# A change to a kernel

A Trainium2 kernel in Tile for eight cores. Each change is traced through the code before it is run; then its result is given, and at the end why.

## The inputs

From the reference program:

~~~python
kernel_name = 'mk_seq_postln_d1_jaxref_r8_7f67aa'
~~~

The reference program's inputs, by name, type and shape, before any split over the cores:

~~~text
L0_attn_X: bfloat16 [1, 1024, 256]
L0_attn_W_in: bfloat16 [768, 256]
L0_attn_b_in: bfloat16 [768]
L0_attn_W_out: bfloat16 [256, 256]
L0_attn_b_out: bfloat16 [256]
L0_ffn_gate_w: bfloat16 [256, 8]
L0_ffn_fc1_w: bfloat16 [8, 256, 256]
L0_ffn_fc1_b: bfloat16 [8, 256]
L0_ffn_fc2_w: bfloat16 [8, 256, 256]
L0_ffn_fc2_b: bfloat16 [8, 256]
L0_ffn_alpha: bfloat16 [8]
~~~

## The kernel

This version passes the check below.

~~~python
import numpy as np
import ml_dtypes
import concourse.bass as bass
from concourse import mybir
from concourse.replica_groups import PhysicalAddress, get_dma_mask_from_physical, logical_to_physical_core_id
BF = mybir.dt.bfloat16
F32 = mybir.dt.float32
U32 = mybir.dt.uint32
ALU = mybir.AluOpType
ACTF = mybir.ActivationFunctionType
AX = mybir.AxisListType
GROUPS = [list(range(8))]
T, D, E = 128, 256, 8
def input_shard_spec():
    return {"L0_attn_X": (None, ("core_a", "core_b", "hbm"), None)}
def _rope_tables():
    rot = 128
    inv = 1.0 / 10000.0 ** (np.arange(0, rot, 2, dtype=np.float64) / rot)
    ang = np.repeat(np.arange(1024, dtype=np.float64)[:, None] * inv[None, :], 2, axis=1)
    sign = np.where(np.arange(rot) % 2 == 0, -1.0, 1.0)
    cos, sin = np.cos(ang), np.sin(ang) * sign
    tab = np.zeros((8, 128, 4, 128))
    for r in range(8):
        rows = slice(r * 128, (r + 1) * 128)
        tab[r, :, 0], tab[r, :, 1] = sin[rows], cos[rows]
        tab[r, :, 2], tab[r, :, 3] = sin[rows].T, cos[rows].T
    return tab.astype(ml_dtypes.bfloat16)
def _selector():
    return np.repeat(np.eye(16), 128, axis=1).astype(ml_dtypes.bfloat16)
def kernel(tc, ins, outs):
    nc = tc.nc
    with tc.sbuf_pool(name="sb", bufs=1) as sb, tc.psum_pool(name="ps", bufs=1) as pp, tc.manual_schedule():
        _body(tc, nc, ins, outs[0], sb, pp)
def _body(tc, nc, ins, out, sb, pp):
    x = ins["L0_attn_X"]
    w_in, w_out = ins["L0_attn_W_in"], ins["L0_attn_W_out"]
    tab_d = nc.inline_tensor(_rope_tables(), name="rope_tab")
    sel_d = nc.inline_tensor(_selector(), name="sel_tab")
    mm = nc.tensor.matmul
    act = nc.scalar.activation
    ve, gp, sp, sc = nc.vector, nc.gpsimd, nc.sync, nc.scalar
    def st(shape, dt, name):
        return sb.tile(shape, dt, name=name)
    def bank(i, name):
        return pp.tile([128, 512], F32, name=name, tag="b%d" % i, bufs=1)
    def pair(shape, name):
        return [st(shape, BF, "%s%d" % (name, k)) for k in range(2)]
    xs = st([128, D], BF, "xs")
    wk = st([128, 2, 256], BF, "wk")
    wv = st([128, 2, 256], BF, "wv")
    wq = st([128, 2, 256], BF, "wq")
    wo = st([128, 2, 256], BF, "wo")
    tab = st([128, 4, 128], BF, "tab")
    brow = st([128, 896], BF, "brow")
    bocol = st([128, 2], BF, "bocol")
    gw = st([128, 2, 8], BF, "gw")
    alp = st([128, 8], BF, "alp")
    b1 = st([16, 128], BF, "b1")
    b1c = st([128, 4], BF, "b1c")
    b1x = st([128, 4, 128], BF, "b1x")
    b2 = st([128, 256], BF, "b2")
    sel = st([16, 2048], BF, "sel")
    w1 = [st([128, 2, 2, 256], BF, "w1_%d" % j) for j in range(4)]
    w2 = [st([128, 2, 2, 256], BF, "w2_%d" % j) for j in range(4)]
    both = st([128, 256], BF, "both")
    swp, idn = both[:, 0:128], both[:, 128:256]
    cen = st([128, 2, 256], BF, "cen")
    ones = st([128, 128], BF, "ones")
    iota8 = st([128, 8], F32, "iota8")
    zero = st([128, 128], BF, "zero")
    dummy = st([128, 1], F32, "dummy")
    ya = st([128, 7, 256], BF, "ya")
    eps = st([128, 1], F32, "eps")
    sp.dma_start(out=wk[:], in_=w_in[256:512].rearrange("(j p) d -> p j d", p=128))
    sp.dma_start(out=xs[:], in_=x[0])
    pid = sc.partition_id()
    sp.dma_start(out=wv[:], in_=w_in[512:768].rearrange("(j p) d -> p j d", p=128))
    sp.dma_start(out=wq[:], in_=w_in[0:256].rearrange("(j p) d -> p j d", p=128))
    sc.dma_start(out=tab[:], in_=tab_d[bass.ds(pid, 1)].rearrange("o p a f -> (o p) a f"))
    sp.dma_start(out=wo[:], in_=w_out[:, :].rearrange("(j p) d -> p j d", p=128))
    def load_w1(j):
        return sp.dma_start(out=w1[j][:], in_=ins["L0_ffn_fc1_w"][2 * j:2 * j + 2].rearrange("e (k p) i -> p e k i", p=128))
    def load_w2(j):
        return sp.dma_start(out=w2[j][:], in_=ins["L0_ffn_fc2_w"][2 * j:2 * j + 2].rearrange("e (k p) i -> p e k i", p=128))
    sp.dma_start(out=gw[:], in_=ins["L0_ffn_gate_w"].rearrange("(k p) e -> p k e", p=128))
    load_w1(0)
    sp.dma_start(out=alp[:], in_=ins["L0_ffn_alpha"].rearrange("(o e) -> o e", o=1).broadcast_to([128, 8]))
    load_w1(1)
    sp.dma_start(out=b1[:], in_=ins["L0_ffn_fc1_b"].rearrange("e (h p) -> (e h) p", p=128))
    sp.dma_start(out=b1c[:], in_=ins["L0_ffn_fc1_b"][0:2].rearrange("e (h p) -> p (e h)", p=128))
    load_w1(2)
    ve.memset(zero[:], 0.0)
    ve.memset(brow[:], 0.0)
    ve.memset(eps[:], 1e-5)
    ve.memset(ones[:], 1.0)
    act(dummy[:], eps[:], ACTF.Sqrt)
    gp.dma_start(out=brow[0:1, 0:768], in_=ins["L0_attn_b_in"].rearrange("(o e) -> o e", o=1))
    gp.affine_select(out=idn, in_=zero[:], compare_op=ALU.not_equal, fill=1.0, base=0, pattern=[[-1, 128]], channel_multiplier=1)
    ve.memset(ya[:, 0:4, :], 0.0)
    idn2 = idn.rearrange("p (i c) -> p i c", c=2)
    swp2 = swp.rearrange("p (i c) -> p i c", c=2)
    ve.tensor_copy(swp2[:, :, 0:1], idn2[:, :, 1:2])
    ve.tensor_copy(swp2[:, :, 1:2], idn2[:, :, 0:1])
    ve.memset(ya[:, 4:7, :], 0.0)
    gp.memset(cen[:], -1.0 / 256)
    gp.dma_start(out=bocol[:], in_=ins["L0_attn_b_out"].rearrange("(j p) -> p j", p=128))
    gp.dma_start(out=sel[:], in_=sel_d[:, :])
    gp.tensor_tensor(cen[:, 0, 0:128], cen[:, 0, 0:128], idn, op=ALU.add)
    gp.tensor_tensor(cen[:, 1, 128:256], cen[:, 1, 128:256], idn, op=ALU.add)
    bq2 = brow[0:1, 0:128].rearrange("o (i c) -> o i c", c=2)
    bqs2 = brow[0:1, 768:896].rearrange("o (i c) -> o i c", c=2)
    gp.tensor_copy(bqs2[:, :, 0:1], bq2[:, :, 1:2])
    gp.tensor_copy(bqs2[:, :, 1:2], bq2[:, :, 0:1])
    tot = pp.tile([128, 1024], F32, name="tot", tag="tot", bufs=1)
    acc = tot[:, 384:640]
    def warm(n, cols=128):
        for _ in range(n):
            mm(tot[:, 0:cols], zero[:, 0:128], zero[:, 0:cols], start=True, stop=True)
    kT, xT, vT = pair([128, 256], "kT"), pair([128, 128], "xT"), pair([128, 256], "vT")
    warm(18)
    pkT = [bank(k, "pkT%d" % k) for k in range(2)]
    for k in range(2):
        for j in range(2):
            mm(pkT[k][:, j * 128:(j + 1) * 128], wk[:, j, k * 128:(k + 1) * 128], idn, start=True, stop=True)
    ve.tensor_copy(kT[0][:], pkT[0][:, 0:256])
    sc.copy(kT[1][:], pkT[1][:, 0:256])
    pxT = [bank(2 + k, "pxT%d" % k) for k in range(2)]
    for k in range(2):
        mm(pxT[k][:, 0:128], xs[:, k * 128:(k + 1) * 128], idn, start=True, stop=True)
    ve.tensor_copy(xT[0][:], pxT[0][:, 0:128])
    sc.copy(xT[1][:], pxT[1][:, 0:128])
    pk = tot[:, 640:896]
    mm(pk[:, 0:256], ones[:], brow[:, 256:512], start=True, stop=False)
    a_loc = st([128, 2], F32, "a_loc")
    a_all = st([128, 8, 2], F32, "a_all")
    a_sum = st([128, 2], F32, "a_sum")
    exchange = tc.collective(replica_groups=GROUPS, shared_outs=[a_all[:]], sems=1)
    cc = exchange.__enter__()
    bof = st([128, 2], F32, "bof")
    gp.tensor_copy(bof[:], bocol[:])
    x2 = pair([128, 128], "x2T")
    for k in range(2):
        gp.tensor_scalar(x2[k][:], xT[k][:], 2.0, bof[:, k:k + 1], op0=ALU.mult, op1=ALU.add)
    gp.memset(b2[:], 0.0)
    for e in range(E):
        gp.memset(iota8[:, e:e + 1], float(e))
    pvT = [bank(4 + k, "pvT%d" % k) for k in range(2)]
    for k in range(2):
        for j in range(2):
            mm(pvT[k][:, j * 128:(j + 1) * 128], wv[:, j, k * 128:(k + 1) * 128], idn, start=True, stop=True)
    ve.tensor_copy(vT[0][:], pvT[0][:, 0:256])
    sc.copy(vT[1][:], pvT[1][:, 0:256])
    pv = bank(2, "pv")
    for k in range(2):
        mm(pk[:, 0:256], xT[k][:], kT[k][:], start=False, stop=(k == 1))
    mm(pv[:, 0:256], ones[:], brow[:, 512:768], start=True, stop=False)
    for k in range(2):
        mm(pv[:, 0:256], xT[k][:], vT[k][:], start=False, stop=(k == 1))
    ksq = st([128, 256], F32, "ksq")
    n2 = st([128, 1], F32, "n2")
    nrm = st([128, 1], F32, "nrm")
    nrm2 = st([128, 1], F32, "nrm2")
    rnb = st([128, 1], BF, "rnb")
    g = st([128, 2, 128], BF, "g")
    pr = st([128, 2, 128], BF, "pr")
    pr2 = st([128, 128], BF, "pr2")
    vs = st([128, 256], BF, "vs")
    act(ksq[:], pk[:, 0:256], ACTF.Square, accum_out=n2[:])
    act(nrm[:], n2[:], ACTF.Sqrt)
    sc.copy(vs[:], pv[:, 0:256])
    sin2 = tab[:, 0, :].rearrange("p (i c) -> p i c", c=2)
    k2v = pk[:, 0:128].rearrange("p (i c) -> p i c", c=2)
    g2v = g[:, 0, :].rearrange("p (i c) -> p i c", c=2)
    ve.tensor_tensor(g[:, 1, :], pk[:, 0:128], tab[:, 1, :], op=ALU.mult)
    for c in range(2):
        ve.tensor_tensor(g2v[:, :, c:c + 1], k2v[:, :, 1 - c:2 - c], sin2[:, :, c:c + 1], op=ALU.mult)
    ve.tensor_scalar(nrm2[:], nrm[:], 1e-12, None, op0=ALU.max)
    with nc.allow_low_precision(reason="matmul operand"):
        ve.reciprocal(rnb[:], nrm2[:])
    ve.tensor_tensor(pr[:], g[:], vs[:, None, 0:128].to_broadcast([128, 2, 128]), op=ALU.mult)
    ve.tensor_tensor(pr2[:], pk[:, 128:256], vs[:, 128:256], op=ALU.mult)
    qT, woT = pair([128, 384], "qT"), pair([128, 256], "woT")
    pqT = [bank(k, "pqT%d" % k) for k in range(2)]
    for k in range(2):
        mm(pqT[k][:, 0:256], wq[:, 0, k * 128:(k + 1) * 128], both[:], start=True, stop=True)
        mm(pqT[k][:, 256:384], wq[:, 1, k * 128:(k + 1) * 128], idn, start=True, stop=True)
    pwo = [bank(3 + k, "pwo%d" % k) for k in range(2)]
    for k in range(2):
        for j in range(2):
            mm(pwo[k][:, 0:256], wo[:, j, k * 128:(k + 1) * 128], cen[:, j, :], start=(j == 0), stop=(j == 1))
    pa = bank(5, "pa")
    mm(pa[:, 0:1], pr[:, 0, :], rnb[:], start=True, stop=False)
    mm(pa[:, 0:1], pr[:, 1, :], rnb[:], start=False, stop=True)
    mm(pa[:, 1:2], pr2[:], rnb[:], start=True, stop=True)
    a_cp = ve.tensor_copy(a_loc[:], pa[:, 0:2])
    (recv,) = cc.sems
    n = cc.remote_dma_broadcast_einops(a_all[:], a_loc[:], remote_sem=recv, repeat="R p f -> S p R f")
    cc.wait_inc(recv, n, acquire=[a_all[:]])
    exchange.__exit__(None, None, None)
    gp.tensor_copy(b1x[:], b1c[:, :, None].to_broadcast([128, 4, 128]))
    late = [lambda: load_w1(3)] + [lambda j=j: load_w2(j) for j in (1, 2, 0, 3)]
    late.append(lambda: sp.dma_start(out=b2[0:8, :], in_=ins["L0_ffn_fc2_b"][:, :]))
    for load in late:
        d = load()
        tc.add_manual_dep(d.ins, a_cp.ins.name, mybir.DependencyInfo(mybir.DependencyClass.Sync, mybir.DependencyReason.DATA), reason="keep the queues free for the exchange")
    sc.copy(qT[0][:], pqT[0][:, 0:384])
    sc.copy(qT[1][:], pqT[1][:, 0:384])
    sc.copy(woT[0][:], pwo[0][:, 0:256])
    sc.copy(woT[1][:], pwo[1][:, 0:256])
    cgw = st([128, 2, 8], BF, "cgw")
    w2g = st([128, 2, 8], BF, "w2g")
    ah = st([128, 8], F32, "ah")
    pcg, pwg = bank(2, "pcg"), bank(0, "pwg")
    for o in range(2):
        for j in range(2):
            mm(pcg[:, o * 8:(o + 1) * 8], cen[:, j, o * 128:(o + 1) * 128], gw[:, j, :], start=(j == 0), stop=(j == 1))
    ve.tensor_copy(cgw[:].rearrange("p a f -> p (a f)"), pcg[:, 0:16])
    ve.tensor_scalar(ah[:], alp[:], 0.5, None, op0=ALU.mult)
    pq = bank(1, "pq")
    pq1 = bank(3, "pq1")
    for c in range(3):
        o = pq[:, c * 128:(c + 1) * 128] if c < 2 else pq1[:, 0:128]
        b = (768, 0, 128)[c]
        mm(o, brow[:, b:b + 128], ones[:], start=True, stop=False)
        for k in range(2):
            mm(o, qT[k][:, c * 128:(c + 1) * 128], xT[k][:], start=False, stop=(k == 1))
    for k in range(2):
        for j in range(2):
            mm(pwg[:, k * 8:(k + 1) * 8], wo[:, j, k * 128:(k + 1) * 128], cgw[:, j, :], start=(j == 0), stop=(j == 1))
    qg = st([128, 2, 128], BF, "qg")
    qr = [st([128, 128], BF, "qr%d" % k) for k in range(2)]
    yT = [st([128, 128], BF, "yT%d" % k) for k in range(2)]
    ve.tensor_tensor(qg[:].rearrange("p a f -> p (a f)"), pq[:, 0:256], tab[:, 2:4, :].rearrange("p a f -> p (a f)"), op=ALU.mult)
    sc.copy(qr[1][:], pq1[:, 0:128])
    sc.copy(w2g[:].rearrange("p a f -> p (a f)"), pwg[:, 0:16])
    pre, pg = tot[:, 640:896], bank(2, "pg")
    hs = {}
    def prefill(j, b):
        h = hs[j] = bank(b, "h%d" % j)
        mm(h[:], b1[:], sel[:, j * 512:(j + 1) * 512], start=True, stop=True)
    pt = bank(1, "pt")
    def add_pt(lhs, rhs, first=False):
        for o in range(2):
            mm(pt[:, o * 128:(o + 1) * 128], lhs[:, o * 128:(o + 1) * 128], rhs, start=first and o == 0, stop=True, skip_group_check=True)
    for k in range(2):
        mm(pre[:, 0:256], x2[k][:], cen[:, k, :], start=(k == 0), stop=False)
    for k in range(2):
        mm(pg[:, 0:8], x2[k][:], cgw[:, k, :], start=(k == 0), stop=False)
    prefill(1, 4)
    for k in range(2):
        add_pt(cen[:, k, :], x2[k][:], first=k == 0)
    ve.reduce_sum(a_sum[:], a_all[:].rearrange("p r f -> p f r"), axis=AX.X)
    ve.tensor_tensor(qr[0][:], qg[:, 0, :], qg[:, 1, :], op=ALU.add)
    ve.tensor_scalar(yT[1][:], qr[1][:], a_sum[:, 1:2], None, op0=ALU.mult)
    ve.tensor_scalar(yT[0][:], qr[0][:], a_sum[:, 0:1], None, op0=ALU.mult)
    for k in (1, 0):
        mm(pre[:, 0:256], yT[k][:], woT[k][:], start=False, stop=(k == 0))
    for k in (1, 0):
        add_pt(woT[k][:], yT[k][:])
    for k in range(2):
        mm(pg[:, 0:8], yT[k][:], w2g[:, k, :], start=False, stop=(k == 1))
    prefill(2, 3)
    sq = st([128, 256], F32, "sq")
    var = st([128, 1], F32, "var")
    sd = st([128, 1], F32, "sd")
    rs = st([128, 1], F32, "rs")
    ptb = pair([128, 128], "ptb")
    lg = st([128, 8], F32, "lg")
    rsc = st([128, 128], BF, "rsc")
    h0s = st([128, 4, 128], BF, "h0s")
    h0b = st([128, 4, 128], BF, "h0b")
    rsb = st([128, 1], BF, "rsb")
    m8 = st([128, 8], F32, "m8")
    mi = st([128, 8], U32, "mi")
    nm = st([128, 1], F32, "nm")
    ld = st([128, 8], F32, "ld")
    th = st([128, 8], F32, "th")
    k1 = st([128, 8], F32, "k1")
    k2 = st([128, 8], F32, "k2")
    ka = st([128, 8], F32, "ka")
    cmb = st([128, 128], BF, "cmb")
    cT = st([128, 128], BF, "cT")
    act(sq[:], pre[:, 0:256], ACTF.Square, accum_out=var[:])
    act(sd[:], var[:], ACTF.Sqrt, scale=1.0 / 256, bias=eps[:])
    act(dummy[:], eps[:], ACTF.Gelu)
    ve.memset(cmb[:], 0.0)
    ve.tensor_copy(ptb[0][:], pt[:, 0:128])
    ve.tensor_copy(lg[:], pg[:, 0:8])
    ve.tensor_copy(ptb[1][:], pt[:, 128:256])
    with nc.allow_low_precision(reason="matmul operand"):
        ve.reciprocal(rsb[:], sd[:])
    ve.max(m8[:], lg[:])
    ve.reciprocal(rs[:], sd[:])
    ve.max_index(mi[:], m8[:], lg[:])
    ve.tensor_scalar(nm[:], m8[:, 0:1], m8[:, 1:2], 0.5, op0=ALU.add, op1=ALU.mult)
    h0 = bank(5, "h0")
    def fc1_0(k, gs):
        for g_ in gs:
            mm(h0[:, g_ * 128:(g_ + 1) * 128], w1[0][:, g_ // 2, k, (g_ % 2) * 128:(g_ % 2) * 128 + 128], ptb[k][:],
               start=(k == 0 and g_ == 0), stop=True, skip_group_check=True)
    fc1_0(0, range(4))
    fc1_0(1, (0, 1))
    pr_ = bank(2, "prs")
    mm(pr_[:, 0:128], rsb[:].to_broadcast([128, 128]), idn, start=True, stop=True)
    fc1_0(1, (2, 3))
    prefill(3, 0)
    x1T = pair([128, 128], "x1T")
    for k in range(2):
        ve.tensor_tensor(x1T[k][:], pr_[:, 0:128], ptb[k][:], op=ALU.mult)
    gp.tensor_scalar(k1[:], iota8[:], mi[:, 0:1], None, op0=ALU.is_equal)
    gp.tensor_scalar(k2[:], iota8[:], mi[:, 1:2], None, op0=ALU.is_equal)
    gp.tensor_tensor(k2[:], k2[:], k1[:], op=ALU.add)
    gp.tensor_tensor(ka[:], k2[:], ah[:], op=ALU.mult)
    ve.tensor_scalar(ld[:], lg[:], nm[:], None, op0=ALU.subtract)
    ve.tensor_copy(rsc[:], pr_[:, 0:128])
    act(th[:], ld[:], ACTF.Tanh, scale=rs[:])
    ve.tensor_tensor(h0s[:], h0[:].rearrange("p (g t) -> p g t", g=4), rsc[:, None, :].to_broadcast([128, 4, 128]), op=ALU.mult)
    ve.scalar_tensor_tensor(cmb[:, 0:8], th[:], 1.0, ka[:], op0=ALU.add, op1=ALU.mult)
    ve.tensor_tensor(h0b[:], h0s[:], b1x[:], op=ALU.add)
    hT = [st([128, 512], BF, "hT%d" % j) for j in range(4)]
    cbb = st([128, 512], BF, "cbb")
    hc = [st([128, 512], BF, "hc%d" % j) for j in range(4)]
    cbs = {}
    def fc1(j, ks=(0, 1)):
        for k in ks:
            for g_ in range(4):
                mm(hs[j][:, g_ * 128:(g_ + 1) * 128], w1[j][:, g_ // 2, k, (g_ % 2) * 128:(g_ % 2) * 128 + 128], x1T[k][:],
                   start=False, stop=True, skip_group_check=True)
        if 1 in ks and j != 3:
            act(hT[j][:], hs[j][:], ACTF.Gelu)
    def spread(i, b):
        cb = cbs[i] = bank(b, "cb%d" % i)
        for e in (2, 3, 0, 1):
            mm(cb[:, e * 128:(e + 1) * 128], cmb[:, 4 * i + e:4 * i + e + 1].to_broadcast([128, 128]), idn, start=True, stop=True)
    def scale(j, es=(0, 1)):
        c = (cbb if j >= 2 else cbs[0])[:, (j % 2) * 256:(j % 2) * 256 + 256].rearrange("p (e t) -> p e t", e=2)
        lo, n = es[0], len(es)
        o, i = [v[j][:].rearrange("p (e h t) -> p e h t", e=2, h=2)[:, lo:lo + n] for v in (hc, hT)]
        ve.tensor_tensor(o, i, c[:, lo:lo + n, None, :].to_broadcast([128, n, 2, 128]), op=ALU.mult)
    def add(lhs, rhs, halves=(0, 1), first=False):
        for c in halves:
            mm(acc[:, c * 128:(c + 1) * 128], lhs, rhs[:, c * 128:(c + 1) * 128], start=first, stop=True, skip_group_check=True)
    def fc2(j, halves=(0, 1)):
        for g_ in range(4):
            add(hc[j][:, g_ * 128:(g_ + 1) * 128], w2[j][:, g_ // 2, g_ % 2, :], halves)
    fc1(1)
    fc1(2)
    fc1(3, (0,))
    spread(0, 2)
    spread(1, 5)
    scale(1, (0,))
    scale(1, (1,))
    fc1(3, (1,))
    act(hT[0][:], h0b[:].rearrange("p g t -> p (g t)"), ACTF.Gelu)
    sc.copy(cbb[:], cbs[1][:])
    act(hT[3][:], hs[3][:], ACTF.Gelu)
    pc = bank(1, "pc")
    mm(pc[:, 0:128], cmb[:], idn, start=True, stop=True)
    for k in range(2):
        mm(acc[:, k * 128:(k + 1) * 128], x1T[k][:], idn, start=True, stop=True, skip_group_check=True)
    sc.copy(cT[:], pc[:, 0:128])
    act(dummy[:], eps[:], ACTF.Sqrt)
    fc2(1)
    scale(0, (0,))
    scale(0, (1,))
    fc2(0)
    scale(2)
    fc2(2)
    scale(3)
    add(cT[:], b2[:])
    fc2(3, (0,))
    fc2(3, (1,))
    bs = st([128, 2, 6], F32, "bs")
    mv = st([128, 2], F32, "mv")
    sd2 = st([128, 1], F32, "sd2")
    rs2 = st([128, 1], F32, "rs2")
    ctr = st([128, 256], BF, "ctr")
    yo = st([128, 256], BF, "yo")
    for c in range(2):
        ve.bn_stats(bs[:, c, :], acc[:, c * 128:(c + 1) * 128])
    ve.bn_aggr(mv[:], bs[:])
    act(sd2[:], mv[:, 1:2], ACTF.Sqrt, bias=eps[:])
    ve.tensor_scalar(ctr[:], acc, mv[:, 0:1], None, op0=ALU.subtract)
    ve.reciprocal(rs2[:], sd2[:])
    ve.tensor_scalar(yo[:], ctr[:], rs2[:], None, op0=ALU.mult)
    sp.dma_start(out=out[0, 0:128], in_=yo[:])
    groups = ((1, 2), (4, 5), (3, 6), (7,))
    slots = out[0].rearrange("(r p) f -> p r f", p=128)
    with tc.collective(replica_groups=GROUPS, shared_outs=[ya[:]], sems=len(groups)) as cc:
        for arm in tc.SwitchCoreId([mybir.EngineType.Pool]):
            first = arm.logical - arm.logical % 8
            rank = arm.logical - first
            phys = [logical_to_physical_core_id(first + r, arm.node_id_4) for r in range(8)]
            masks = [get_dma_mask_from_physical(p, phys[0]) for p in phys]
            home = PhysicalAddress.from_phys(phys[0])
            if rank:
                sem = cc.sems[[rank in group for group in groups].index(True)]
                cc.remote_dma(ya[:, rank - 1, :], yo[:], remote_sem=sem, pid=home.pnc, routing_id=home.rid, dma_engine_mask=masks[rank])
            else:
                cc.wait_entry_barrier(synchronizes=[ya[:]])
                for sem, group in zip(cc.sems, groups):
                    cc.wait_inc(sem, sum(bin(masks[r]).count("1") for r in group), acquire=[ya[:, r - 1, :] for r in group])
    for group in groups:
        step = group[-1] - group[0] or 1
        lo, hi = group[0], group[-1] + 1
        sp.dma_start(out=slots[:, lo:hi:step, :], in_=ya[:, lo - 1:hi - 1:step, :])
~~~

## The check

Each version is built for the chip and then run in the instruction-level simulator with its race detector on. The run must end, and the outputs must be finite and agree with the reference within bounds. A version can fail by a data race, a semaphore race, a deadlock, NaN or inf, wrong values, a read of memory that it has not written, or a refusal by the build. The simulator fills memory that was never written with NaN and refuses most reads of bytes that still belong to an earlier tile. Tile gives a tile its slot at its first write; tiles of one tag take their slots in the order in which the code first writes them, while other ready work may be reordered; a deadlock over slots is found when the kernel is built.

## Change 1, to the kernel above

~~~diff
--- before.py
+++ after.py
@@ -272,12 +272,11 @@
     rsb = st([128, 1], BF, "rsb")
     m8 = st([128, 8], F32, "m8")
     mi = st([128, 8], U32, "mi")
-    nm = st([128, 1], F32, "nm")
-    ld = st([128, 8], F32, "ld")
-    th = st([128, 8], F32, "th")
-    k1 = st([128, 8], F32, "k1")
-    k2 = st([128, 8], F32, "k2")
-    ka = st([128, 8], F32, "ka")
+    gap = st([128, 1], F32, "gap")
+    th = st([128, 1], F32, "th")
+    k12 = st([128, 2, 8], F32, "k12")
+    kpm = st([128, 2, 8], F32, "kpm")
+    kpa = st([128, 2, 8], F32, "kpa")
     cmb = st([128, 128], BF, "cmb")
     cT = st([128, 128], BF, "cT")
     act(sq[:], pre[:, 0:256], ACTF.Square, accum_out=var[:])
@@ -285,14 +284,14 @@
     act(dummy[:], eps[:], ACTF.Gelu)
     ve.memset(cmb[:], 0.0)
     ve.tensor_copy(ptb[0][:], pt[:, 0:128])
-    ve.tensor_copy(lg[:], pg[:, 0:8])
+    ve.tensor_scalar(lg[:], pg[:, 0:8], 0.5, None, op0=ALU.mult)
     ve.tensor_copy(ptb[1][:], pt[:, 128:256])
     with nc.allow_low_precision(reason="matmul operand"):
         ve.reciprocal(rsb[:], sd[:])
     ve.max(m8[:], lg[:])
     ve.reciprocal(rs[:], sd[:])
     ve.max_index(mi[:], m8[:], lg[:])
-    ve.tensor_scalar(nm[:], m8[:, 0:1], m8[:, 1:2], 0.5, op0=ALU.add, op1=ALU.mult)
+    ve.tensor_tensor(gap[:], m8[:, 0:1], m8[:, 1:2], op=ALU.subtract)
     h0 = bank(5, "h0")
     def fc1_0(k, gs):
         for g_ in gs:
@@ -307,15 +306,18 @@
     x1T = pair([128, 128], "x1T")
     for k in range(2):
         ve.tensor_tensor(x1T[k][:], pr_[:, 0:128], ptb[k][:], op=ALU.mult)
-    gp.tensor_scalar(k1[:], iota8[:], mi[:, 0:1], None, op0=ALU.is_equal)
-    gp.tensor_scalar(k2[:], iota8[:], mi[:, 1:2], None, op0=ALU.is_equal)
-    gp.tensor_tensor(k2[:], k2[:], k1[:], op=ALU.add)
-    gp.tensor_tensor(ka[:], k2[:], ah[:], op=ALU.mult)
-    ve.tensor_scalar(ld[:], lg[:], nm[:], None, op0=ALU.subtract)
+    gp.tensor_tensor(k12[:], iota8[:, None, :].to_broadcast([128, 2, 8]), mi[:, 0:2, None].to_broadcast([128, 2, 8]), op=ALU.is_equal)
+    gp.tensor_tensor(kpm[:, 0], k12[:, 0], k12[:, 1], op=ALU.add)
+    gp.tensor_tensor(kpm[:, 1], k12[:, 0], k12[:, 1], op=ALU.subtract)
+    gp.tensor_tensor(kpa[:], kpm[:], ah[:, None, :].to_broadcast([128, 2, 8]), op=ALU.mult)
     ve.tensor_copy(rsc[:], pr_[:, 0:128])
-    act(th[:], ld[:], ACTF.Tanh, scale=rs[:])
-    ve.tensor_tensor(h0s[:], h0[:].rearrange("p (g t) -> p g t", g=4), rsc[:, None, :].to_broadcast([128, 4, 128]), op=ALU.mult)
-    ve.scalar_tensor_tensor(cmb[:, 0:8], th[:], 1.0, ka[:], op0=ALU.add, op1=ALU.mult)
+    act(th[:], gap[:], ACTF.Tanh, scale=rs[:])
+    def h0_scaled(e):
+        ve.tensor_tensor(h0s[:, 2 * e:2 * e + 2], h0[:, 256 * e:256 * e + 256].rearrange("p (g t) -> p g t", g=2),
+                         rsc[:, None, :].to_broadcast([128, 2, 128]), op=ALU.mult)
+    h0_scaled(0)
+    ve.scalar_tensor_tensor(cmb[:, 0:8], kpa[:, 1], th[:], kpa[:, 0], op0=ALU.mult, op1=ALU.add)
+    h0_scaled(1)
     ve.tensor_tensor(h0b[:], h0s[:], b1x[:], op=ALU.add)
     hT = [st([128, 512], BF, "hT%d" % j) for j in range(4)]
     cbb = st([128, 512], BF, "cbb")
@@ -338,38 +340,36 @@
         o, i = [v[j][:].rearrange("p (e h t) -> p e h t", e=2, h=2)[:, lo:lo + n] for v in (hc, hT)]
         ve.tensor_tensor(o, i, c[:, lo:lo + n, None, :].to_broadcast([128, n, 2, 128]), op=ALU.mult)
     def add(lhs, rhs, halves=(0, 1), first=False):
-        for c in halves:
-            mm(acc[:, c * 128:(c + 1) * 128], lhs, rhs[:, c * 128:(c + 1) * 128], start=first, stop=True, skip_group_check=True)
+        return [mm(acc[:, c * 128:(c + 1) * 128], lhs, rhs[:, c * 128:(c + 1) * 128], start=first, stop=True, skip_group_check=True)
+                for c in halves]
     def fc2(j, halves=(0, 1)):
-        for g_ in range(4):
-            add(hc[j][:, g_ * 128:(g_ + 1) * 128], w2[j][:, g_ // 2, g_ % 2, :], halves)
+        return sum((add(hc[j][:, g_ * 128:(g_ + 1) * 128], w2[j][:, g_ // 2, g_ % 2, :], halves) for g_ in range(4)), [])
     fc1(1)
     fc1(2)
-    fc1(3, (0,))
     spread(0, 2)
     spread(1, 5)
     scale(1, (0,))
     scale(1, (1,))
-    fc1(3, (1,))
-    act(hT[0][:], h0b[:].rearrange("p g t -> p (g t)"), ACTF.Gelu)
-    sc.copy(cbb[:], cbs[1][:])
-    act(hT[3][:], hs[3][:], ACTF.Gelu)
     pc = bank(1, "pc")
     mm(pc[:, 0:128], cmb[:], idn, start=True, stop=True)
+    fc1(3)
+    sc.copy(cbb[:], cbs[1][:])
+    act(hT[0][:], h0b[:].rearrange("p g t -> p (g t)"), ACTF.Gelu)
+    sc.copy(cT[:], pc[:, 0:128])
+    act(hT[3][:], hs[3][:], ACTF.Gelu)
     for k in range(2):
         mm(acc[:, k * 128:(k + 1) * 128], x1T[k][:], idn, start=True, stop=True, skip_group_check=True)
-    sc.copy(cT[:], pc[:, 0:128])
     act(dummy[:], eps[:], ACTF.Sqrt)
     fc2(1)
+    scale(2)
+    fc2(2)
     scale(0, (0,))
     scale(0, (1,))
     fc2(0)
-    scale(2)
-    fc2(2)
     scale(3)
     add(cT[:], b2[:])
     fc2(3, (0,))
-    fc2(3, (1,))
+    last = fc2(3, (1,))
     bs = st([128, 2, 6], F32, "bs")
     mv = st([128, 2], F32, "mv")
     sd2 = st([128, 1], F32, "sd2")
@@ -377,7 +377,9 @@
     ctr = st([128, 256], BF, "ctr")
     yo = st([128, 256], BF, "yo")
     for c in range(2):
-        ve.bn_stats(bs[:, c, :], acc[:, c * 128:(c + 1) * 128])
+        stat = ve.bn_stats(bs[:, c, :], acc[:, c * 128:(c + 1) * 128])
+        for m in last if c == 0 else ():
+            tc.declare_no_dep(stat.ins, m.ins)
     ve.bn_aggr(mv[:], bs[:])
     act(sd2[:], mv[:, 1:2], ACTF.Sqrt, bias=eps[:])
     ve.tensor_scalar(ctr[:], acc, mv[:, 0:1], None, op0=ALU.subtract)
~~~

### Trace

1. The hunks, in order.
 - Tiles `nm, ld, k1, k2, ka` and the [128,8] `th` go. `gap` [128,1], `th` [128,1] and `k12, kpm, kpa` [128,2,8] F32 come.
 - `lg` becomes half the logits, read from `pg` (tag b2). `gap` replaces `nm`.
 - Four Pool instructions build `kpa`. `th` is the tanh of `gap`. The `h0` scaling (tag b5) splits in two halves around the write of `cmb`.
 - `add` and `fc2` return lists of matmuls.
 - `fc1(3)` (tag b0) moves behind both spreads (b2, b5) and `pc` (b1). The ACT copies and Gelus are reordered, and `scale(2)`/`fc2(2)` move before `scale(0)`/`fc2(0)`.
 - `tc.declare_no_dep(stat.ins, m.ins)` names the first `bn_stats` and the four matmuls of `fc2(3, (1,))`, all in `tot`.

2. Gate arithmetic. Before: `nm` = (m1+m2)/2, `th` = tanh(rs·(l−nm)), `cmb` = (th+1)·(k1+k2)·ah. For the top expert the argument is rs·(m1−m2)/2, for the second its negative, so the weights are ah(1+t) and ah(1−t). Now `lg` = l/2 and `gap` = m8[0]−m8[1] = (m1−m2)/2, so t = tanh(rs·gap). With `kpa[:, 0]` = (k1+k2)·ah and `kpa[:, 1]` = (k1−k2)·ah, `cmb` = kpa1·t + kpa0. Top gives ah·t+ah, second gives −ah·t+ah, any other expert 0. The values agree. Halving does not change the order, and `max_index` compares `m8` with the same `lg`. No other reader of `lg` remains in the printed code, so its rescaling leaks nowhere.

3. Shapes and operands. `iota8[:, None, :]` broadcasts to [128,2,8], with e along the last axis. `mi[:, 0:2, None]` broadcasts with the rank along the middle axis. Hence `k12[:, r, e]` = (e == index r). The inputs are F32 and U32 on Pool. Could that mix miscompare? The Trainium skill says the ordinary elementwise path computes in fp32, and indices up to 7 are exact there; it lists no same-dtype rule for this compare, so a builder check remains a small unknown. All operands are SBUF, which Pool needs since it has no PSUM access.

4. Writers before readers. `iota8` is filled by the Pool memsets during the exchange, `ah` by `ve.tensor_scalar(ah[:], ...)`, `mi` by `ve.max_index`, all earlier in the code. `k12`, `kpm`, `kpa` are each written in full before their reads; `kpm[:, 0]` and `kpm[:, 1]` together cover what `kpa` reads. Every Pool instruction stays in its own partitions, so the hazard between Q7 cores does not arise. `rs` comes from `ve.reciprocal(rs[:], sd[:])` before the ACT Tanh. `scalar_tensor_tensor` keeps its order in0, scalar, in1: (`kpa[:, 1]`, `th`, `kpa[:, 0]`), with `th` a legal [128,1] scalar.

5. `h0_scaled`. e=0 reads h0 columns 0:256 into `h0s[:, 0:2]`; e=1 reads 256:512 into `h0s[:, 2:4]`. Each side is [128,2,128]. Both precede `h0b`, so `h0s` is complete at that read.

6. Does the new order form a cycle over slots?
 - PE: fc1(1), fc1(2), spread(0) in b2, spread(1) in b5, pc in b1, fc1(3) in b0, then the acc seeds and fc2(1), (2), (0), (3).
 - b2 needs the `pr_` readers done: the x1T products and `rsc`, all earlier on DVE. b5 needs both `h0_scaled` done, also earlier on DVE. The second of these stands behind the write of `cmb`, which needs `th`, from `gap` and `rs`, and `kpa`, from `mi`, `iota8` and `ah`. None needs a later PE instruction.
 - b1 needs the `pt` readers done: the two `ptb` copies, earlier still. Bank tag 0 already holds h3, so `fc1(3)` takes no new slot.
 - ACT: Gelu hT1, hT2, copy cbb (after spread 1), Gelu hT0 (after h0b), copy cT (after pc), Gelu hT3 (after fc1(3)). Each source is issued on PE or DVE without needing a later ACT instruction.
 - DVE: scale(1) halves need cb0 and hT1; scale(2) needs cbb and hT2; scale(0) needs hT0; scale(3) needs hT3. Every edge points backward in code order, which rules out a cycle.

7. Accumulation. The two seed matmuls use `start=True`. `tot` has 1024 fp32 columns, two banks, with the boundary at column 512. `acc` is 384:640, so half 0 is columns 384:512, the end of the first bank, and half 1 is 512:640, the start of the second. Each start clears a different bank's bits, and every later add finds its columns set by the seed. The second bank also holds `pre` at 640:896, whose only reader, the `Square`, precedes. Reordering fc2(0) and fc2(2) changes only rounding.

8. The `declare_no_dep` call. `last` is the list from `fc2(3, (1,))`: g_ = 0..3, one matmul each, output acc[:, 128:256] = tot 512:640. The stat with c=0 reads acc[:, 0:128] = tot 384:512. Do these share a bank? 512·4 bytes = 2048, exactly one bank, so the read is in the first bank and the four writes in the second. The skill's rule about two engines in one bank × quadrant is not touched, and no byte is shared.

9. Could the call also free the stat from `fc2(3, (0,))`? Those four matmuls are not in the list; the loop covers `last` alone, so the true producer edge stays, on the g_=3 matmul of half 0. If the tracker had merged the two halves into one edge on the newest PE instruction, the wait would be too weak. The internals of `declare_no_dep` are not printed, so that remains an unknown. For c=1, the conditional yields `()`, so its edges stand. `bn_aggr` and `ctr` follow that stat, and `ctr` reads all of `acc` with its own dependencies intact.

10. List plumbing. `sum((...), [])` joins four one-element lists. Calls with both halves ignore their results. `stat.ins` follows the printed use of `a_cp.ins`. The exchange, the output gather and their semaphores are unchanged.

11. Weighing. The gate identity holds, the order is free of cycles, and every new tile is written before its read. The riskiest new access is the first `bn_stats` running beside the last four matmuls; `acc = tot[:, 384:640]` closes it by placing the halves in different banks. Residual doubts are the handling of `declare_no_dep` and the F32/U32 compare. The forecast is a pass.

Verdict before the run: it passes the check (chance of passing: 82 in 100).

### Result

The version was refused by the build.

~~~text
AssertionError: tensor_tensor on nc.gpsimd: is_equal with in0 dt.float32, in1 dt.uint32 and out dt.float32 has no Pool-engine datapath: with a floating-point out the Pool engine runs only pow, or add, subtract and mult on floating-point inputs (neuron-cc: NCC_IBIR766 "the Pool engine only supports pow/add/subtract/mult for float TensorTensor", or NCC_IXCG966 / NCC_IXCG083 when in0 is a 32- or 64-bit integer); use nc.vector.tensor_tensor
~~~

## Trying a fix

The message refuses a `tensor_tensor` on `nc.gpsimd` with `is_equal`, in0 float32, in1 uint32, out float32. Only the added line writing `k12[:]` fits: `iota8` and `k12` are F32, `mi` is U32. With a floating-point out, Pool runs only pow, or add, subtract and mult on floating-point inputs, so casting `mi` would not help. Step 3 left this open. The repair must supply both masks before `kpm`; `tensor_scalar` on Pool with a `mi` column passed before the change and leaves the DVE order alone. The other Pool `tensor_tensor` lines meet the rule. A second build fault sits behind this one: a build with only the masks mended was refused because `declare_no_dep` lacks its required keyword `reason`. The added call gets one, as `add_manual_dep` has.

~~~diff
--- before.py
+++ after.py
@@ -307,5 +307,6 @@
     for k in range(2):
         ve.tensor_tensor(x1T[k][:], pr_[:, 0:128], ptb[k][:], op=ALU.mult)
-    gp.tensor_tensor(k12[:], iota8[:, None, :].to_broadcast([128, 2, 8]), mi[:, 0:2, None].to_broadcast([128, 2, 8]), op=ALU.is_equal)
+    gp.tensor_scalar(k12[:, 0], iota8[:], mi[:, 0:1], None, op0=ALU.is_equal)
+    gp.tensor_scalar(k12[:, 1], iota8[:], mi[:, 1:2], None, op0=ALU.is_equal)
     gp.tensor_tensor(kpm[:, 0], k12[:, 0], k12[:, 1], op=ALU.add)
     gp.tensor_tensor(kpm[:, 1], k12[:, 0], k12[:, 1], op=ALU.subtract)
@@ -380,5 +381,5 @@
         stat = ve.bn_stats(bs[:, c, :], acc[:, c * 128:(c + 1) * 128])
         for m in last if c == 0 else ():
-            tc.declare_no_dep(stat.ins, m.ins)
+            tc.declare_no_dep(stat.ins, m.ins, reason="the halves of acc lie in different banks")
     ve.bn_aggr(mv[:], bs[:])
     act(sd2[:], mv[:, 1:2], ACTF.Sqrt, bias=eps[:])
~~~

The masks return to an instruction form that built before, and `declare_no_dep` gets the keyword that the build demanded. Values, tiles and engine order stay as the change meant them. The remaining risk is how `declare_no_dep` takes its two instructions, and whether the first `bn_stats` still waits for `fc2(3, (0,))`. The split of `tot` at column 512 keeps the freed accesses in different banks, so a pass is likely. Chance of passing: 80 in 100.

The patched version passed the check.

The pass confirms that the build takes both changed places and that the check accepts the first `bn_stats` with the `declare_no_dep` call in place; the patched version was not run on a chip. The patch cures the fault for the check and adds no needless order. It gives up the single fused compare: Pool issues two instructions for `k12`. The `nc.vector.tensor_tensor` that the message advises is another place to mend. The printed run tests both hunks together, neither alone.

## Why change 1 failed

The deciding rule comes from the build's message: the operations that Pool's `tensor_tensor` has for a floating-point out leave out every compare. It is applied to the instruction itself, so no order of events matters. Before the change the index was a per-partition scalar of `gp.tensor_scalar`, a form that this rule does not name; the fusion made it a second tensor operand.

The second fault has its own rule: `tc.declare_no_dep` takes `reason` as a required keyword argument. The original kernel has no such call, so nothing there could meet it. The message for this second fault is not printed; the printed run shows only that the build accepts the call with `reason`.

On a chip. The build refuses this version, so no program exists and nothing reaches a chip.

The trace in hindsight. Step 3 went wrong. It reached the right instruction, saw "F32 and U32 on Pool", asked "Could that mix miscompare?", and answered with the exactness of small indices in fp32. That is a question of values; whether Pool has the operation at all was left as "a small unknown". The code did show the change of form, from `gp.tensor_scalar` with a scalar index to `gp.tensor_tensor` with a U32 tensor, used nowhere else on Pool.

Step 11 weighed the wrong risk: it called the first `bn_stats` the riskiest new access, kept the compare as a residual doubt and forecast a pass. Step 10 compared `stat.ins` with the printed use of `a_cp.ins` but did not check the arguments of `declare_no_dep`, which were the second fault; the printed `add_manual_dep` call, with its `reason=`, was a hint. Recounted, the gate arithmetic in step 2 and the bank split of `acc` at column 512 in steps 7 and 8 hold, and the patched version passed with both in place.

To carry over. When a change puts a tensor_tensor on Pool, for instance by fusing tensor_scalar calls, check the op and all three dtypes against what Pool runs: with a floating-point out, only pow, or add, subtract and mult on floating-point inputs. A compare with such an out belongs on the Vector engine, or stays a Pool tensor_scalar where its index is one value per partition.
